# A change to a kernel

A Trainium2 kernel in raw Bass. Each change is traced through the code before it is run; then its result is given, and at the end why.

## The inputs

From the reference program:

~~~python
kernel_name = 'mk_seq_postln_d2_jaxref_r8_02b5e2'
~~~

The reference program's inputs, by name, type and shape:

~~~text
L0_attn_x: float32 [4, 256, 256]
L0_attn_wq: float32 [256, 256]
L0_attn_wk: float32 [256, 256]
L0_attn_wv: float32 [256, 256]
L0_attn_wo: float32 [256, 256]
L0_attn_fq1_w: float32 [16, 16]
L0_attn_fq1_b: float32 [16]
L0_attn_fq2_w: float32 [16, 16]
L0_attn_fq2_b: float32 [16]
L0_attn_fk1_w: float32 [16, 16]
L0_attn_fk1_b: float32 [16]
L0_attn_fk2_w: float32 [16, 16]
L0_attn_fk2_b: float32 [16]
L0_attn_norm_w: float32 [16]
L0_ffn_W_gate: float32 [16, 256]
L0_ffn_W_qkv: float32 [768, 256]
L1_attn_qkv_w: float32 [6144, 256]
L1_attn_out_w: float32 [256, 2048]
L1_attn_gate_w: float32 [2048, 256]
L1_attn_norm_w: float32 [2048]
L1_ffn_norm1_w: float32 [256]
L1_ffn_norm2_w: float32 [256]
L1_ffn_wq: float32 [256, 2048]
L1_ffn_wk: float32 [256, 512]
L1_ffn_wv: float32 [256, 512]
L1_ffn_wo: float32 [2048, 256]
L1_ffn_gate_w: float32 [256, 8]
L1_ffn_w1: float32 [8, 256, 512]
L1_ffn_w3: float32 [8, 256, 512]
L1_ffn_w2: float32 [8, 512, 256]
~~~

## The kernel

This version passes the check below. Parts that the changes do not touch are left out, as marked.

~~~python
from contextlib import ExitStack
import numpy as np
import concourse.bass as bass
from concourse import mybir
F32 = mybir.dt.float32
F32R = mybir.dt.float32r
BF16 = mybir.dt.bfloat16
ALU = mybir.AluOpType
ACT = mybir.ActivationFunctionType
X = mybir.AxisListType.X
P = 128
LEAD = 8
EPS = 1e-5
BATCH, SEQ, D = 4, 256, 256
TOK = BATCH * SEQ
NT = TOK // P
KD = D // P
# ... lines 18 to 23 left out
GROUP = HQ // HKV
EXPERTS, FF = 8, 512
C_IDENT = 0
C_TRI = C_IDENT + P
C_NEG = C_TRI + CAUSAL
C_PAR = C_NEG + CAUSAL
C_IOTA = C_PAR + 2
C_END = C_IOTA + 16
class Core:
# ... lines 33 to 38 stand in the diff
        self.ident = self.consts[:, C_IDENT:C_IDENT + P]
        self.tri = self.consts[:, C_TRI:C_TRI + CAUSAL]
        self.parity = self.consts[:, C_PAR:C_PAR + 2]
        self.iota = self.consts[:, C_IOTA:C_IOTA + 16]
        self.ident16 = self.tile(ctx, "ident16", [P, P], BF16)
        self.neg16 = self.tile(ctx, "neg16", [P, CAUSAL], BF16)
        self.warm16 = self.tile(ctx, "warm16", [P, 512], BF16)
        self.x = self.tile(ctx, "x", [P, NT, D])
        self.y = self.tile(ctx, "y", [P, NT, D])
        self.scratch = self.tile(ctx, "scratch", [P, NT, D])
        self.w_gated = self.tile(ctx, "w_gated", [P, KD, 3 * D + H0])
        self.wh_gated = self.tile(ctx, "wh_gated", [P, KD, 3 * D + H0], F32R)
        self.wl_gated = self.tile(ctx, "wl_gated", [P, KD, 3 * D + H0], F32R)
        self.xT = self.tile(ctx, "xT", [P, KD, TOK])
        self.xTh = self.tile(ctx, "xTh", [P, KD, TOK], F32R)
        self.xTl = self.tile(ctx, "xTl", [P, KD, TOK], F32R)
    def tile(self, ctx, name, shape, dt=F32):
# ... lines 56 to 61 stand in the diff
class Chain:
    def __init__(self, eng, sem, base=0):
        self.eng, self.sem, self.base, self.n = eng, sem, base, 0
    def __call__(self, ins):
        self.n += 1
        ins.then_inc(self.sem, 1)
        self.eng.wait_ge(self.sem, self.base + self.n)
def split_product(pe, out, wh, wl, xh, xl, ks):
    passes = [(wh, xl), (wl, xh), (wh, xh)]
    n = 0
    for k in ks:
        for w, x in passes:
            mm = pe.matmul(out, w(k), x(k), start=(n == 0), stop=(n == 3 * len(ks) - 1))
            n += 1
    return mm
def keep_warm(c, pe, out, n):
    for _ in range(n):
        pe.matmul(out, c.warm16[:, 0:P], c.warm16[:, 0:out.shape[1]], start=True, stop=True)
def layer0_linear_attention(c):
    nc, ps = c.nc, c.ps
    SLOTS = 2
    QUADS = 4
    PAD = 32
    with ExitStack() as ctx:
        def sb(name, shape, dt=F32):
            return c.tile(ctx, "a_" + name, shape, dt)
        w = sb("w", [P, 3, KD, D])
        wh = sb("wh", [P, 3, KD, D], F32R)
        wl = sb("wl", [P, 3, KD, D], F32R)
# ... lines 91 to 107 left out
        par_bias = sb("par_bias", [P, 2])
        x_in, x_in_2, w_in, loaded = c.sems(ctx, "a", "x_in x_in_2 w_in loaded")
        pe_sems = p_ps, map_ps, s_ps, pv_ps, o_turned, on_turned, wo_ps = c.sems(ctx, "a", "p_ps map_ps s_ps pv_ps o_turned on_turned wo_ps")
        dve_sems = x_split, w_hi, w_split, v_copied, qmap_ready, kmap_ready, sm_ready, sum_ready, var_ready, r_ready, on_ready, oT_ready, y_ready, bias_ready = c.sems(
            ctx, "a", "x_split w_hi w_split v_copied qmap_ready kmap_ready sm_ready sum_ready var_ready r_ready on_ready oT_ready y_ready bias_ready")
# ... lines 113 to 118 stand in the diff
            for n in range(2):
                half = slice(n * 512, (n + 1) * 512)
                sp.dma_start(c.xT[:, :, half], c.dram["xT"][:, :, half]).then_inc((x_in, x_in_2)[n], 16)
                if n == 0:
                    sp.dma_start(w[:], c.dram["w0"]).then_inc(w_in, 16)
            sp.dma_start(maps[:], c.dram["maps"]).then_inc(loaded, 16)
            sp.dma_start(vecs[:], c.dram["vecs"]).then_inc(loaded, 16)
            sp.dma_start(c.consts[:], c.dram["consts"]).then_inc(loaded, 16)
            sp.dma_start(wo[:], c.dram["wo0"]).then_inc(loaded, 16)
            sp.dma_start(c.x[:], c.dram["x"]).then_inc(loaded, 16)
            sp.dma_start(c.w_gated[:], c.dram["w_gated"]).then_inc(next_in, 16)
        @block.gpsimd
        def _(pool):
            pool.memset(c.warm16[:], 0.0).then_inc(zeroed, 1)
            pool.memset(v_pad[:], 0.0).then_inc(zeroed, 1)
            pool.memset(q_rows[:], 0.0).then_inc(zeroed, 1)
            pool.wait_ge(next_in, 16)
            pool.tensor_copy(c.wh_gated[:], c.w_gated[:]).then_inc(next_hi, 1)
            pool.wait_ge(next_hi, 1)
            pool.tensor_tensor(c.wl_gated[:], c.w_gated[:], c.wh_gated[:].bitcast(F32), ALU.subtract)
        @block.vector
        def _(dve):
            give_lead(dve, dve_sems)
            def low(n):
                half = slice(n * 512, (n + 1) * 512)
                dve.wait_ge(x_hi, LEAD + n + 1)
                dve.tensor_tensor(c.xTl[:, :, half], c.xT[:, :, half], c.xTh[:, :, half].bitcast(F32), ALU.subtract).then_inc(x_split, 1)
            low(0)
            dve.wait_ge(w_in, 16)
            for n in range(3):
                dve.tensor_copy(wh[:, n], w[:, n]).then_inc(w_hi, 1)
                dve.wait_ge(w_hi, LEAD + n + 1)
                dve.tensor_tensor(wl[:, n], w[:, n], wh[:, n].bitcast(F32), ALU.subtract).then_inc(w_split, 1)
                if n == 1:
                    low(1)
            dve.wait_ge(loaded, 16 * 5)
# ... lines 155 to 158 left out
            dve.wait_ge(p_ready, LEAD + 12)
            dve.wait_ge(zeroed, 2)
            with dve.Fori(0, BATCH // SLOTS) as i:
                def at(u):
                    return SLOTS * i + u
                def prepare(u):
                    dve.wait_ge(pv_ps, LEAD + QUADS * (SLOTS * i + u) - QUADS * SLOTS + QUADS)
                    dve.tensor_scalar(v_pad[:, u].rearrange("p t h r -> p (t h) r")[:, :, 0:HD0],
                                      v_all[:, bass.ds(at(u) * TPB, TPB), :].rearrange("p t (h d) -> p (t h) d", h=H0), 1.0, None, ALU.mult).then_inc(v_copied, 1)
# ... lines 168 to 187 left out
                def scale(u):
# ... lines 189 to 197 left out
                def add(u):
# ... lines 199 to 330 left out
                def turn(u):
                    pe.wait_ge(o_ready, LEAD + 2 * at(u) + 2)
                    pe.wait_ge(y_ready, LEAD + at(u))
                    for t in range(TPB):
                        for j in range(4):
                            mm = pe.transpose(ps[:, 1 + t, j * P:(j + 1) * P], o_sb[:, j // 2, j % 2 * SEQ + t * P:j % 2 * SEQ + (t + 1) * P], c.ident)
                        mm.then_inc(o_turned, 1)
# ... lines 338 to 374 left out
def normalise(c, tag, src, dst, rms=False, turned=None, weight=None, store=False, following=None, rms_too=None):
    nc, ps = c.nc, c.ps
    with ExitStack() as ctx:
        def sb(name, shape, dt=F32):
            return c.tile(ctx, f"{tag}_{name}", shape, dt)
        stats = sb("stats", [P, NT, 6])
        mv = sb("mv", [P, NT, 2])
        var = sb("var", [P, NT])
        sd = sb("sd", [P, NT])
        rstd = sb("rstd", [P, NT])
# ... lines 385 to 387 left out
        wcol = sb("wcol", [P, KD])
# ... lines 389 to 391 left out
        w_in, stat_done, mean_done, var_ready, sd_ready, rstd_ready, n_ready, turn_ps, hi_ready, lo_ready, stored = c.norm_sems
# ... lines 393 to 410 left out
        def _(dve):
# ... lines 412 to 444 left out
            if turned in ("split", "both"):
                for n in range(4):
                    half, k = n // 2, n % 2
                    dve.wait_ge(hi_ready, so["hi_ready"] + n + 1)
                    cols = slice(half * 512, (half + 1) * 512)
# ... lines 450 to 455 left out
        def _(act):
# ... lines 457 to 481 left out
        def _(pe):
            if turned:
                keep_warm(c, pe, ps[:, 7, :], 20)
            for n in range(4 if turned else 0):
                half, k = n // 2, n % 2
                pe.wait_ge(n_ready, so["n_ready"] + 4 * half + 4)
# ... lines 488 to 498 left out
def layer0_gated_attention(c, following):
    nc, ps = c.nc, c.ps
    QKV = 3 * D
    SLOTS = 2
# ... lines 503 to 505 left out
    with ExitStack() as ctx:
        def sb(name, shape, dt=F32):
            return c.tile(ctx, "g_" + name, shape, dt)
        wh, wl = c.wh_gated, c.wl_gated
        z_T = sb("z_T", [H0, TOK])
        gate = sb("gate", [P, 6, NT, H0])
        gstat = sb("gstat", [P, 6, NT])
        picked = sb("picked", [P, 2, H0, HD0])
# ... lines 514 to 518 left out
        q_T = sb("q_T", [P, SLOTS, KD, SEQ])
        v_seq = sb("v_seq", [P, SLOTS, TPB, PAD])
# ... lines 521 to 526 left out
        table = sb("table", [P, 1])
        pool_sems = (padded,) = c.sems(ctx, "g", "padded")
        pe_sems = z_ps, lg_ps, kv_ps, q_ps, kT_ps, s_ps, t_ps, pv_ps, o_turned = c.sems(
            ctx, "g", "z_ps lg_ps kv_ps q_ps kT_ps s_ps t_ps pv_ps o_turned")
        dve_sems = z_ready, picked_ps, k_ready, copied, nm_ready, pT_ready, rs_ready, o_scaled, kT_copied, chain = c.sems(
            ctx, "g", "z_ready picked_ps k_ready copied nm_ready pT_ready rs_ready o_scaled kT_copied chain")
        act_sems = z_copied, e_ready, q_ready, kT_ready, p_ready, o_ready = c.sems(ctx, "g", "z_copied e_ready q_ready kT_ready p_ready o_ready")
# ... lines 534 to 539 stand in the diff
            give_lead(pool, pool_sems)
            pool.memset(c.scratch[:], 0.0).then_inc(padded, 1)
            pool.memset(v_pad[:], 0.0).then_inc(padded, 1)
            pool.wait_ge(padded, LEAD + 2)
            pool.memset(v_pad[:, :, HD0:HD0 + 1], 1.0).then_inc(padded, 1)
# ... lines 545 to 547 left out
        def _(dve):
            give_lead(dve, dve_sems)
            link = Chain(dve, chain, LEAD)
            z, e, cand, one_hot, top_hot, eq = (gate[:, n] for n in range(6))
            nmax, esum, emax, erec, top, first = (gstat[:, n] for n in range(6))
            def wide(a):
                return a.unsqueeze(2).broadcast_to((P, NT, H0))
            dve.wait_ge(lg_ps, LEAD + 1)
            logits = ps[:, 0, 0:NT * H0].rearrange("p (t h) -> p t h", t=NT)
            link(dve.tensor_reduce(nmax, logits, X, ALU.max, negate=True))
            dve.tensor_tensor(z, logits, wide(nmax), ALU.add).then_inc(z_ready, 1)
# ... lines 559 to 569 left out
            for t in range(NT):
# ... lines 571 to 573 left out
                dve.tensor_tensor(picked[:, 1], kv[:, 1], top_hot[:, t, :].unsqueeze(2).broadcast_to((P, H0, HD0)), ALU.mult).then_inc(picked_ps, 1)
# ... lines 575 to 577 left out
                for par in range(2):
                    dst = k_pad[:, t, par, :].rearrange("p (g r) -> p g r", g=4)[:, :, par * HD0:(par + 1) * HD0]
                    dve.tensor_copy(dst, k_tok[:, t, :].unsqueeze(1).broadcast_to((P, 4, HD0))).then_inc(k_ready, 1)
            dve.wait_ge(padded, LEAD + 4)
            for n in range(4):
                half, par = n // 2, n % 2
                dve.wait_ge(kT_ps, LEAD + n + 1)
                for g in range(2, 4) if half else ():
                    rows = slice(32 * g, 32 * g + 32)
                    dve.tensor_copy(k_rows[rows, 2 * g + par, half * 512:(half + 1) * 512], ps[rows, 1 + n, :]).then_inc(kT_copied, 1)
# ... lines 588 to 617 left out
        def _(act):
# ... lines 619 to 696 left out
                def turn(n):
                    pe.wait_ge(p_ready, LEAD + ITEMS * i + n + 1)
                    pe.wait_ge(pT_ready, LEAD + ITEMS * i + n - 1)
                    for b in range(3):
                        mm = pe.transpose(ps[:, 3 + n % 2, b * P:(b + 1) * P], probs[:, n % 4, b * P:(b + 1) * P], c.ident)
                    mm.then_inc(t_ps, 1)
# ... lines 703 to 731 left out
class DecayWeights:
    PROJ = KD * 4 * P
    def __init__(self, c, ctx):
        def sb(name, shape, dt=F32):
            return c.tile(ctx, "d_" + name, shape, dt)
        self.c = c
        self.stage = sb("stage", [P, self.PROJ + D + 1])
        self.wh = sb("wh", [P, KD, 3 * P], F32R)
        self.wl = sb("wl", [P, KD, 3 * P], F32R)
# ... lines 741 to 744 left out
        self.nought = sb("nought", [P, 1])
        self.loaded, self.zeroed, self.w_hi, self.w_split, self.wo_scaled, self.wo_high, self.wo_split = c.sems(
            ctx, "d", "loaded zeroed w_hi w_split wo_scaled wo_high wo_split")
    def load(self, sp):
        sp.dma_start(self.stage[:], self.c.dram["w_decay"][0]).then_inc(self.loaded, 16)
    def split(self, pool, n):
        nought = self.nought[:].unsqueeze(1)
        stage = self.stage[:, 0:self.PROJ].rearrange("p (k n) -> p k n", k=KD)
        pool.tensor_tensor(self.wh[:], stage[:, :, 0:3 * P], nought.broadcast_to((P, KD, 3 * P)), ALU.add).then_inc(self.w_hi, 1)
        pool.tensor_tensor(self.wv[:], stage[:, :, 3 * P:], nought.broadcast_to((P, KD, P)), ALU.add)
        pool.wait_ge(self.w_hi, n)
        pool.tensor_tensor(self.wl[:], stage[:, :, 0:3 * P], self.wh[:].bitcast(F32), ALU.subtract).then_inc(self.w_split, 1)
# ... lines 757 to 770 left out
    nc, ps = c.nc, c.ps
    with ExitStack() as ctx:
        def sb(name, shape, dt=F32):
            return c.tile(ctx, "d_" + name, shape, dt)
        stage, wh, wl, wv, w_split = pre.stage, pre.wh, pre.wl, pre.wv, pre.w_split
# ... lines 776 to 783 left out
        gate = sb("gate", [P, TOK])
# ... lines 785 to 792 left out
        stage_in, decay_in = c.sems(ctx, "d", "stage_in decay_in")
        pe_sems = proj_ps, s_ps, pv_ps, op_ps = c.sems(ctx, "d", "proj_ps s_ps pv_ps op_ps")
        dve_sems = sm_ready, og_ready, qk_lo, out_lo = c.sems(ctx, "d", "sm_ready og_ready qk_lo out_lo")
        act_sems = evac, sq_ready, qk_hi, out_hi = c.sems(ctx, "d", "evac sq_ready qk_hi out_hi")
        pool_sems = (sq_added,) = c.sems(ctx, "d", "sq_added")
        zeroed, ss_ps, var_ready, sd_ready, rs_ready = c.sems(ctx, "d", "zeros ss_ps var_ready sd_ready rs_ready")
# ... lines 799 to 973 left out
        def sb(name, shape, dt=F32):
            return c.tile(ctx, "e_" + name, shape, dt)
        self.stage = sb("stage", [P, 1 + GROUP, KD, P])
        self.wh = sb("wh", [P, 1 + GROUP, KD, P], F32R)
        self.wl = sb("wl", [P, 1 + GROUP, KD, P], F32R)
# ... lines 979 to 982 left out
        self.loaded, self.tables_in, self.hi = c.sems(ctx, "e", "loaded tables_in hi")
        self.c = c
    def load(self, sp):
        dram = self.c.dram
# ... lines 987 to 991 left out
    def split(self, eng):
        eng.wait_ge(self.loaded, 32)
        eng.tensor_copy(self.wh[:], self.stage[:]).then_inc(self.hi, 1)
        eng.tensor_copy(self.wvh[:], self.wv[:]).then_inc(self.hi, 1)
        eng.wait_ge(self.hi, 2)
        eng.tensor_tensor(self.wl[:], self.stage[:], self.wh[:].bitcast(F32), ALU.subtract)
        eng.tensor_tensor(self.wvl[:], self.wv[:], self.wvh[:].bitcast(F32), ALU.subtract)
def layer1_grouped_attention(c, pre, spent):
    nc, ps = c.nc, c.ps
    PIECES = 1 + GROUP
    with ExitStack() as ctx:
        def sb(name, shape, dt=F32):
            return c.tile(ctx, "e_" + name, shape, dt)
        stage, wh, wl, rope = pre.stage, pre.wh, pre.wl, pre.rope
# ... lines 1006 to 1021 left out
        table = sb("table", [P, 1])
        stage_in, wo_in = c.sems(ctx, "e", "stage_in wo_in")
        pe_sems = proj_ps, v_ps, s_ps, t_ps, pv_ps, wo_ps = c.sems(ctx, "e", "proj_ps v_ps s_ps t_ps pv_ps wo_ps")
        dve_sems = w_hi, w_split, turned_ps, nm_ready, rs_ready, v_copied, pT_ready, wo_high, wo_split, o_low = c.sems(
            ctx, "e", "w_hi w_split turned_ps nm_ready rs_ready v_copied pT_ready wo_high wo_split o_low")
        act_sems = v_ready, p_ready, o_high = c.sems(ctx, "e", "v_ready p_ready o_high")
# ... lines 1028 to 1036 left out
        at = {key: n for n, key in enumerate(ring)}
        order = [r for r in ring if r[0] != "s"]
        first = [("k", 1), ("k", 0), ("q", 2 * GROUP), ("q", 2 * GROUP + 1)]
# ... lines 1040 to 1151 left out
        def _(act):
# ... lines 1153 to 1156 left out
            with act.Fori(0, HKV) as g:
                act.activation(table[:], c.iota[:, 0:1], ACT.Exp)
                for t in range(ITEMS + 3):
                    if t < ITEMS:
                        act.wait_ge(nm_ready, LEAD + 2 * (ITEMS * g + t) + 2)
                        act.wait_ge(t_ps, LEAD + ITEMS * g + t - 3)
                        bank = ps[:, 4 + at["s", t] % 2, :]
# ... lines 1164 to 1177 left out
        def _(pe):
# ... lines 1179 to 1184 left out
            def project_v(t):
                if t >= 2:
                    pe.wait_ge(v_ready, LEAD + t - 1)
                tok = slice(t * P, (t + 1) * P)
# ... lines 1189 to 1205 left out
            with pe.Fori(0, HKV) as g:
                for t in range(ITEMS + 4):
                    if t < ITEMS:
                        b = t % 4
                        if b == 0:
                            pe.wait_ge(roped, LEAD + len(first) + len(order) * g + 2 * (t // 4))
                        freed(pe, g, ("s", t))
                        bank, q = ps[:, 4 + at["s", t] % 2, :], q_T[:, t // 4 % 2, b * SEQ:(b + 1) * SEQ]
# ... lines 1214 to 1216 left out
                        pe.matmul(bank[:, P:CAUSAL], q[:, P:SEQ], keys, start=False, stop=True).then_inc(s_ps, 1)
                    if t in project_at:
                        key = project_at[t]
                        pe.wait_ge(w_split, LEAD + PIECES * g + (2 if t >= 4 * (GROUP - 1) else 0))
                        freed(pe, g, key)
                        project(key)
                    if t >= 4:
# ... lines 1224 to 1226 left out
                        for o, ws, ready in ((o_hi, (wo_lo, wo_hi), o_high), (o_lo, (wo_hi,), o_low)):
                            pe.wait_ge(ready, LEAD + ITEMS * g + u + 1)
                            for h in range(TPB):
                                for w in ws:
                                    mm = pe.matmul(ps[:, u % 4, h * D:(h + 1) * D], o[:, u % 2, h * P:(h + 1) * P], w[:, u // 4, :],
                                                   start=False, stop=False, skip_group_check=True)
                        mm.then_inc(wo_ps, 1)
                    if 2 <= t < ITEMS + 2:
# ... lines 1235 to 1237 left out
                        for n in range(3):
                            mm = pe.transpose(ps[:, 6, n * P:(n + 1) * P], probs[:, u % 4, n * P:(n + 1) * P], c.ident)
                        mm.then_inc(t_ps, 1)
                    if 3 <= t < ITEMS + 3:
                        u, b = t - 3, (t - 3) % 4
                        if u == 0:
                            pe.wait_ge(v_copied, LEAD + g + 1)
                        pe.wait_ge(pT_ready, LEAD + ITEMS * g + u + 1)
                        pe.wait_ge(o_low, LEAD + ITEMS * g + u)
# ... lines 1247 to 1332 stand in the diff
                link(dve.tensor_tensor(eq, values, wide(largest), ALU.is_equal))
                link(dve.scalar_tensor_tensor(cand, eq, -16.0, iota, ALU.mult, ALU.add))
                link(dve.tensor_reduce(first, cand, X, ALU.min))
                link(dve.tensor_tensor(hot, cand, wide(first), ALU.is_equal))
# ... lines 1337 to 1432 stand in the diff
        layer0_linear_attention(c)
        normalise(c, "n1", c.y, c.x, turned="split")
        with ExitStack() as held:
            decay = DecayWeights(c, held)
            layer0_gated_attention(c, decay)
            grouped = GroupedWeights(c, held)
            normalise(c, "n2", c.y, c.x, turned="both", following=grouped)
            layer1_decay_attention(c, decay, grouped)
# ... lines 1441 to 1450 stand in the diff
    ident = np.eye(P)
    key, q = np.mgrid[0:P, 0:P]
    tri = (q >= key).astype(np.float32)
    tri3 = np.concatenate([tri, np.ones((P, P)), tri], axis=1)
    neg = np.where(key <= q, 0.0, -1e30).T
    neg3 = np.concatenate([neg, np.zeros((P, P)), neg], axis=1)
    par = np.stack([(np.arange(P) // HD0 % 2 == n) * float(HD0) ** -0.5 for n in range(2)], axis=1)
    iota = np.tile(np.arange(16.0), (P, 1))
    return np.concatenate([ident, tri3, neg3, par, iota], axis=1).astype(np.float32)
# ... lines 1460 to 1476 left out
def kernel(**inputs):
# ... lines 1478 to 1518 left out
    dram = {}
    for name in arrays:
        arrays[name] = np.ascontiguousarray(arrays[name])
        dram[name] = nc.dram_tensor("in_" + name, arrays[name].shape, mybir.dt.from_np(arrays[name].dtype), kind="ExternalInput").ap()
# ... lines 1523 to 1526 left out
~~~

## The check

Each version is built for the chip and then run in the instruction-level simulator with its race detector on. The run must end, and the outputs must be finite and agree with the reference within bounds. A version can fail by a data race, a semaphore race, a deadlock, NaN or inf, wrong values, a read of memory that it has not written, or a refusal by the build. The simulator fills memory that was never written with NaN and refuses most reads of bytes that still belong to an earlier tile. The race detector takes semaphore waits and drains, with what follows from them, as order. Queue order serves between TensorE's matmuls and transposes, except in the row-tile case below; on another engine it does not order a compute instruction's write after an earlier compute instruction's read, whatever the distance. It also counts as data races, when nothing orders them, two engines on one PSUM bank and 32-partition quadrant, reads included; two matmuls from different row tiles of one tiling mode into one bank and quadrant; and two Pool instructions in which different Q7 cores both read or both write the same 16 partitions, the cores being counted from each operand's start partition. A wait on an engine's compute instruction covers its earlier compute instructions. Most reads of SBUF or PSUM bytes last written under another tensor's name are refused, padding included.

## Change 1, to the kernel above

~~~diff
--- before.py
+++ after.py
@@ -33,6 +33,7 @@
     def __init__(self, nc, dram, out, ctx):
         self.nc, self.dram, self.out, self.ctx = nc, dram, out, ctx
         self.ps = ctx.enter_context(nc.psum_tensor("ps", [P, 8, 512], F32))
+        self.spent = []
         self.norm_sems, self.norm_counts = None, dict.fromkeys(
             "w_in stat_done mean_done var_ready sd_ready rstd_ready n_ready turn_ps hi_ready lo_ready stored".split(), 0)
         self.consts = self.tile(ctx, "consts", [P, C_END])
@@ -56,6 +57,8 @@
         return ctx.enter_context(self.nc.sbuf_tensor(name, shape, dt))
     def sems(self, ctx, prefix, names):
         return [self.ctx.enter_context(self.nc.semaphore(f"{prefix}_{n}")) for n in names.split()]
+    def cleared_sems(self, names):
+        return [self.spent.pop(0) for _ in names.split()]
 def give_lead(eng, sems):
     for s in sems:
         eng.sem_inc(s, LEAD)
@@ -113,6 +116,7 @@
         act_sems = x_hi, p_ready, qrows_ready, second_q, second_k, o_ready, sq_ready, sd_ready = c.sems(
             ctx, "a", "x_hi p_ready qrows_ready second_q second_k o_ready sq_ready sd_ready")
         zeroed, next_in, next_hi = c.sems(ctx, "a", "zeroed next_in next_hi")
+        c.spent += [x_in, x_in_2, w_in, loaded, zeroed, next_in, next_hi, *pe_sems, *dve_sems, *act_sems]
         block = ctx.enter_context(nc.Block())
         @block.sync
         def _(sp):
@@ -534,6 +538,8 @@
         block = ctx.enter_context(nc.Block())
         @block.sync
         def _(sp):
+            for sem in c.spent:
+                sp.sem_clear(sem)
             following.load(sp)
         @block.gpsimd
         def _(pool):
@@ -1247,86 +1253,142 @@
                         out, s = ps[:, 7, 0:SEQ], probsT[:, u % 2, :]
                         pe.matmul(out, v[:, TPB * b, :], s[:, 0:SEQ], start=True, stop=False)
                         pe.matmul(out[:, P:SEQ], v[:, TPB * b + 1, :], s[:, SEQ:CAUSAL], start=False, stop=True).then_inc(pv_ps, 1)
-class ExpertWeights:
+TILE = 256
+TILES = (2 * TOK + EXPERTS * (TILE - 1)) // TILE
+SLOTS = TILES * TILE
+def need(eng, sem, value):
+    if value > 0:
+        eng.wait_ge(sem, value)
+class RoutedExperts:
     W1, W3, W2, WC = 0, KD * FF, 2 * KD * FF, 3 * KD * FF
     def __init__(self, c, ctx):
         def sb(name, shape, dt=F32):
             return c.tile(ctx, "f_" + name, shape, dt)
         self.c = c
-        self.stage = sb("stage", [P, self.WC])
-        self.wh = [sb(f"wh{n}", [P, self.WC], F32R) for n in range(2)]
-        self.wl = [sb(f"wl{n}", [P, self.WC], F32R) for n in range(2)]
+        self.rows = c.nc.dram_tensor("slot_rows", (SLOTS, D), F32).ap()
+        self.outs = c.nc.dram_tensor("slot_outs", (SLOTS, D), F32).ap()
         self.wg = sb("wg", [P, KD, EXPERTS])
         self.wgh = sb("wgh", [P, KD, EXPERTS], F32R)
         self.wgl = sb("wgl", [P, KD, EXPERTS], F32R)
-        self.nought = sb("nought", [P, 1])
-        self.loaded, self.rest_in, self.hi, self.w_hi, self.w_split, self.w2_split = c.sems(ctx, "f", "loaded rest_in hi w_hi w_split w2_split")
+        self.ones16 = sb("ones16", [P, P], BF16)
+        self.before16 = sb("before16", [P, P], BF16)
+        self.wcol = sb("wcol", [P, KD])
+        self.loaded, self.norm_in, self.rows_zeroed, self.hi, self.made = c.sems(ctx, "f", "loaded norm_in rows_zeroed hi made")
     def load(self, sp):
         sp.dma_start(self.wg[:], self.c.dram["w_router"]).then_inc(self.loaded, 16)
-        for start in (self.W1, self.W3, self.W2):
-            part = slice(start, start + KD * FF)
-            sp.dma_start(self.stage[:, part], self.c.dram["w_experts"][0][:, part]).then_inc(self.loaded if start == self.W1 else self.rest_in, 16)
-    def split(self, pool, slot, n, cols, done):
-        nought = self.nought[:].broadcast_to((P, cols.stop - cols.start))
-        pool.tensor_tensor(self.wh[slot][:, cols], self.stage[:, cols], nought, ALU.add).then_inc(self.w_hi, 1)
-        pool.wait_ge(self.w_hi, n)
-        pool.tensor_tensor(self.wl[slot][:, cols], self.stage[:, cols], self.wh[slot][:, cols].bitcast(F32), ALU.subtract).then_inc(done, 1)
+        sp.dma_start(self.wcol[:], self.c.dram["norm2"]).then_inc(self.norm_in, 16)
+        zeros = self.c.warm16[:].bitcast(F32).unsqueeze(1).broadcast_to((P, SLOTS // P, D))
+        sp.dma_start(self.rows.rearrange("(n p) d -> p n d", p=P), zeros).then_inc(self.rows_zeroed, 16)
     def prepare(self, pool):
-        pool.memset(self.nought[:], 0.0).then_inc(self.hi, 1)
+        pool.wait_ge(self.loaded, 16)
+        pool.tensor_copy(self.wgh[:], self.wg[:]).then_inc(self.hi, 1)
         pool.wait_ge(self.hi, 1)
-        pool.wait_ge(self.loaded, 32)
-        pool.tensor_copy(self.wgh[:], self.wg[:]).then_inc(self.hi, 1)
-        pool.wait_ge(self.hi, 2)
-        pool.tensor_tensor(self.wgl[:], self.wg[:], self.wgh[:].bitcast(F32), ALU.subtract)
-        self.split(pool, 0, 1, slice(self.W1, self.W1 + KD * FF), self.w_split)
+        pool.tensor_tensor(self.wgl[:], self.wg[:], self.wgh[:].bitcast(F32), ALU.subtract).then_inc(self.made, 1)
+        pool.memset(self.ones16[:], 1.0).then_inc(self.made, 1)
+        pool.tensor_tensor(self.before16[:], self.c.tri[:, 0:P], self.c.ident, ALU.subtract).then_inc(self.made, 1)
 def layer1_experts(c, pre):
     nc, ps = c.nc, c.ps
     W1, W3, W2, WC = pre.W1, pre.W3, pre.W2, pre.WC
     FT = FF // P
+    PARTS = (slice(W1, W3), slice(W3, W2), slice(W2, WC))
+    GATHERS = 4
     with ExitStack() as ctx:
         def sb(name, shape, dt=F32):
             return c.tile(ctx, "f_" + name, shape, dt)
-        stage, wh, wl, wgh, wgl, w_split, w2_split = pre.stage, pre.wh, pre.wl, pre.wgh, pre.wgl, pre.w_split, pre.w2_split
         z_T = sb("z_T", [EXPERTS, TOK])
-        lg = sb("lg", [P, 8, NT, EXPERTS])
+        lg = sb("lg", [P, 6, NT, EXPERTS])
+        hots = sb("hots", [P, 2, NT, EXPERTS])
+        hot16 = sb("hot16", [P, NT * EXPERTS], BF16)
         gs = sb("gs", [P, 8, NT])
-        weight = sb("weight", [P, EXPERTS, NT])
-        act1 = sb("act1", [P, 2, 512])
+        limit = sb("limit", [P, 16])
+        earlier = sb("earlier", [P, EXPERTS + 1, EXPERTS])
+        used = sb("used", [P, EXPERTS, 4])
+        used_before = sb("used_before", [P, EXPERTS + 1, EXPERTS * 4])
+        base = sb("base", [P, EXPERTS + 1])
+        slot_of = sb("slot_of", [P, NT, EXPERTS])
+        picked = sb("picked", [P, 2, NT, EXPERTS])
+        slot_f = sb("slot_f", [P, 2, NT])
+        expert_f = sb("expert_f", [1, TILES])
+        slots = sb("slots", [P, 2, NT], mybir.dt.int32)
+        ended = sb("ended", [1, TILES, EXPERTS])
+        expert_of = sb("expert_of", [1, TILES], mybir.dt.int32)
+        table = sb("table", [P, 1])
+        stage = [sb(f"stage{n}", [P, WC]) for n in range(2)]
+        wh = [sb(f"wh{n}", [P, WC], F32R) for n in range(2)]
+        wl = [sb(f"wl{n}", [P, WC], F32R) for n in range(2)]
+        rows = sb("rows", [P, TILES, 2, D])
+        xh, xl = (w[:].rearrange("p k n -> p (k n)")[:, 0:2 * KD * TILE].rearrange("p (a k t) -> p a k t", a=2, k=KD) for w in (c.wh_gated, c.wl_gated))
+        act1 = c.w_gated[:].rearrange("p k n -> p (k n)")[:, 0:1024].rearrange("p (a n) -> p a n", a=2)
         hid = sb("hid", [P, 2, 512])
-        hidh = sb("hidh", [P, 2, FT, 512], F32R)
-        hidl = sb("hidl", [P, 2, FT, 512], F32R)
-        (stage_in,) = c.sems(ctx, "f", "stage_in")
-        pe_sems = z_ps, lg_ps, a_ps, b_ps, o_ps = c.sems(ctx, "f", "z_ps lg_ps a_ps b_ps o_ps")
-        dve_sems = chain, d_ready, w_ready, h_ready, lo_ready, acc = c.sems(ctx, "f", "chain d_ready w_ready h_ready lo_ready acc")
-        act_sems = z_copied, ex_ready, silu_ready, hi_ready = c.sems(ctx, "f", "z_copied ex_ready silu_ready hi_ready")
+        hidh = sb("hidh", [P, 2, FT, TILE], F32R)
+        hidl = sb("hidl", [P, 2, FT, TILE], F32R)
+        back = [c.xT[:].rearrange("p k (a d) -> p (k a) d", d=D), c.scratch[:]]
+        stats = sb("stats", [P, NT, 6])
+        mv = sb("mv", [P, NT, 2])
+        var = sb("var", [P, NT])
+        sd = sb("sd", [P, NT])
+        rstd = sb("rstd", [P, NT])
+        stage_in = c.sems(ctx, "f", "stage_in0 stage_in1")
+        rows_in = c.sems(ctx, "f", "rows_in0 rows_in1 rows_in2")
+        back_in = c.sems(ctx, "f", " ".join(f"back_in{n}" for n in range(GATHERS)))
+        scattered, outs_in, stored = c.sems(ctx, "f", "scattered outs_in stored")
+        z_ps, lg_ps, rank_ps, t_ps, a_ps, b_ps, y_ps = c.cleared_sems("z_ps lg_ps rank_ps t_ps a_ps b_ps y_ps")
+        chain, hot_ready, slots_ready, expert_ready, d_ready, p_ready, w_split, x_low, h_ready, lo_ready, y_out, var_ready, rstd_ready, n_ready = c.cleared_sems(
+            "chain hot_ready slots_ready expert_ready d_ready p_ready w_split x_low h_ready lo_ready y_out var_ready rstd_ready n_ready")
+        z_copied, ex_ready, w_high, x_high, silu_ready, hi_ready, sd_ready = c.cleared_sems("z_copied ex_ready w_high x_high silu_ready hi_ready sd_ready")
         block = ctx.enter_context(nc.Block())
-        STEPS = 2 * 2 * FT
+        chunks = ((0, 1), (1, 5), (5, TILES))
+        def rows_landed(eng, j):
+            n = next(n for n, (first, last) in enumerate(chunks) if j < last)
+            eng.wait_ge(rows_in[n], 16)
         @block.sync
         def _(sp):
-            sp.wait_ge(w2_split, 1)
-            with sp.Fori(0, EXPERTS) as e:
-                sp.wait_ge(w_split, e + 2)
-                sp.dma_start(stage[:], c.dram["w_experts"][bass.ds(e + 1, 1)].rearrange("a p n -> p (a n)")).then_inc(stage_in, 16)
+            def load_weights(j):
+                if j >= 2:
+                    sp.wait_ge(w_split, 3 * (j - 2) + 3)
+                expert = sp.value_load(expert_of[0:1, j:j + 1], min_val=0, max_val=EXPERTS)
+                sp.dma_start(stage[j % 2][:], c.dram["w_experts"][bass.ds(expert, 1)].rearrange("a p n -> p (a n)")).then_inc(stage_in[j % 2], 16)
+            sp.wait_ge(expert_ready, 1)
+            load_weights(0)
+            load_weights(1)
+            sp.wait_ge(scattered, 16 * 2 * NT)
+            for n, (first, last) in enumerate(chunks):
+                sp.dma_start(rows[:, first:last].rearrange("p j h d -> p (j h) d"),
+                             pre.rows[first * TILE:last * TILE, :].rearrange("(n p) d -> p n d", p=P)).then_inc(rows_in[n], 16)
+            for j in range(TILES + 1):
+                if j + 2 < TILES:
+                    load_weights(j + 2)
+                if j >= 1:
+                    sp.wait_ge(y_out, j)
+                    sp.dma_start(pre.outs[(j - 1) * TILE:j * TILE, :].rearrange("(h p) d -> p h d", p=P), rows[:, j - 1]).then_inc(outs_in, 16)
+            for t in range(NT):
+                sp.wait_ge(n_ready, t + 1)
+                sp.dma_start(c.out[:, t, :], c.x[:, t, :]).then_inc(stored, 16)
+            sp.wait_ge(stored, 16 * NT)
         @block.gpsimd
         def _(pool):
-            pool.wait_ge(pre.rest_in, 32)
-            pre.split(pool, 0, 2, slice(W3, W3 + KD * FF), w_split)
-            pre.split(pool, 0, 3, slice(W2, W2 + KD * FF), w2_split)
-            with pool.Fori(0, EXPERTS // 2) as i:
-                for slot, expert in ((1, 1), (0, 2)):
-                    pool.wait_ge(o_ps, LEAD + 16 * i + 8 * (expert - 1))
-                    pool.wait_ge(stage_in, 32 * i + 16 * expert)
-                    pre.split(pool, slot, 2 * i + expert + 3, slice(0, WC), w_split)
+            pool.wait_ge(pre.rows_zeroed, 16)
+            pool.wait_ge(slots_ready, 1)
+            for t in range(NT):
+                for k in range(2):
+                    pool.indirect_dma_start(pre.rows, bass.IndirectOffsetOnAxis(slots[:, k, t:t + 1].bitcast(mybir.dt.uint32), 0), c.scratch[:, t, :], None).then_inc(scattered, 16)
+            pool.wait_ge(outs_in, 16 * TILES)
+            for t in range(NT):
+                for k in range(2):
+                    pool.indirect_dma_start(back[k][:, t, :], None, pre.outs, bass.IndirectOffsetOnAxis(slots[:, k, t:t + 1].bitcast(mybir.dt.uint32), 0)).then_inc(back_in[t * GATHERS // NT], 16)
         @block.vector
         def _(dve):
-            give_lead(dve, dve_sems)
-            link = Chain(dve, chain, LEAD)
-            logits, eq, cand, hot1, rest, hot2, w_1, w_2 = (lg[:, n] for n in range(8))
+            link = Chain(dve, chain)
+            logits, eq, cand, rest, w_1, w_2 = (lg[:, n] for n in range(6))
+            hot1, hot2 = hots[:, 0], hots[:, 1]
             m1, m2, first, diff, ex, den, p1, p2 = (gs[:, n] for n in range(8))
             def wide(a):
                 return a.unsqueeze(2).broadcast_to((P, NT, EXPERTS))
             iota = c.iota[:, 0:EXPERTS].unsqueeze(1).broadcast_to((P, NT, EXPERTS))
-            dve.wait_ge(lg_ps, LEAD + 1)
+            link(dve.tensor_scalar(limit[:], c.iota, float(TILE), None, ALU.mult))
+            link(dve.tensor_tensor(earlier[:], c.iota[:, 0:EXPERTS].unsqueeze(1).broadcast_to((P, EXPERTS + 1, EXPERTS)),
+                                   c.iota[:, 0:EXPERTS + 1].unsqueeze(2).broadcast_to((P, EXPERTS + 1, EXPERTS)), ALU.is_lt))
+            dve.wait_ge(lg_ps, 1)
             link(dve.tensor_copy(logits.rearrange("p t e -> p (t e)"), ps[:, 0, 0:NT * EXPERTS]))
             def best(values, largest, hot):
                 link(dve.tensor_reduce(largest, values, X, ALU.max))
@@ -1337,96 +1399,205 @@
             best(logits, m1, hot1)
             link(dve.scalar_tensor_tensor(rest, hot1, -1e30, logits, ALU.mult, ALU.add))
             best(rest, m2, hot2)
+            dve.tensor_tensor(hot16[:].rearrange("p (t e) -> p t e", e=EXPERTS), hot1, hot2, ALU.add).then_inc(hot_ready, 1)
             dve.tensor_tensor(diff, m2, m1, ALU.subtract).then_inc(d_ready, 1)
-            dve.wait_ge(ex_ready, LEAD + 1)
+            dve.wait_ge(rank_ps, 1)
+            link(dve.tensor_tensor(used[:], ps[:, 2, 0:EXPERTS].unsqueeze(2).broadcast_to((P, EXPERTS, 4)),
+                                   limit[:, 0:4].unsqueeze(1).broadcast_to((P, EXPERTS, 4)), ALU.is_gt))
+            link(dve.tensor_tensor(used_before[:].rearrange("p a (e j) -> p a e j", j=4), used[:].unsqueeze(1).broadcast_to((P, EXPERTS + 1, EXPERTS, 4)),
+                                   earlier[:].unsqueeze(3).broadcast_to((P, EXPERTS + 1, EXPERTS, 4)), ALU.mult))
+            link(dve.tensor_reduce(base[:], used_before[:], X, ALU.add))
+            link(dve.tensor_scalar(base[:], base[:], float(TILE), None, ALU.mult))
+            link(dve.tensor_tensor(slot_of[:], ps[:, 1, 0:NT * EXPERTS].rearrange("p (t e) -> p t e", e=EXPERTS),
+                                   base[:, 0:EXPERTS].unsqueeze(1).broadcast_to((P, NT, EXPERTS)), ALU.add))
+            link(dve.tensor_tensor(picked[:], hots[:], slot_of[:].unsqueeze(1).broadcast_to((P, 2, NT, EXPERTS)), ALU.mult))
+            link(dve.tensor_reduce(slot_f[:], picked[:], X, ALU.add))
+            dve.tensor_copy(slots[:], slot_f[:]).then_inc(slots_ready, 1)
+            link(dve.tensor_tensor(ended[:], base[0:1, 1:EXPERTS + 1].unsqueeze(1).broadcast_to((1, TILES, EXPERTS)),
+                                   limit[0:1, 0:TILES].unsqueeze(2).broadcast_to((1, TILES, EXPERTS)), ALU.is_le))
+            link(dve.tensor_reduce(expert_f[:], ended[:], X, ALU.add))
+            dve.tensor_copy(expert_of[:], expert_f[:]).then_inc(expert_ready, 1)
+            dve.wait_ge(ex_ready, 1)
             link(dve.tensor_scalar(den, ex, 1.0, None, ALU.add))
             link(dve.reciprocal(p1, den))
-            link(dve.tensor_tensor(p2, p1, ex, ALU.mult))
-            link(dve.tensor_tensor(w_1, hot1, wide(p1), ALU.mult))
-            link(dve.tensor_tensor(w_2, hot2, wide(p2), ALU.mult))
-            dve.tensor_tensor(weight[:].rearrange("p e t -> p t e"), w_1, w_2, ALU.add).then_inc(w_ready, 1)
+            dve.tensor_tensor(p2, p1, ex, ALU.mult).then_inc(p_ready, 1)
             for t in range(NT):
-                dve.tensor_tensor(c.y[:, t, :], c.y[:, t, :], c.x[:, t, :], ALU.add).then_inc(acc, 1)
-            dve.wait_ge(w_ready, LEAD + 1)
-            with dve.Fori(0, EXPERTS // 2) as i:
-                def down(s):
-                    for t in range(4):
-                        n = 4 * s + t
-                        tok = s % 2 * 4 + t
-                        dve.wait_ge(o_ps, LEAD + 16 * i + n + 1)
-                        dve.wait_ge(acc, LEAD + NT + 16 * i + n - 7)
-                        dve.scalar_tensor_tensor(c.y[:, tok, :], ps[:, 6 + n % 2, 0:D], weight[:, bass.ds(2 * i + s // 2, 1), tok:tok + 1].rearrange("p a b -> p (a b)"),
-                                                 c.y[:, tok, :], ALU.mult, ALU.add).then_inc(acc, 1)
-                for n in range(STEPS):
-                    s, f = n // FT, n % FT
-                    dve.wait_ge(b_ps, LEAD + STEPS * i + n + 1)
-                    dve.wait_ge(silu_ready, LEAD + STEPS * i + n + 1)
-                    dve.wait_ge(hi_ready, LEAD + STEPS * i + n - 1)
-                    dve.tensor_tensor(hid[:, n % 2, :], act1[:, n % 2, :], ps[:, 4 + n % 2, :], ALU.mult).then_inc(h_ready, 1)
-                    dve.wait_ge(hi_ready, LEAD + STEPS * i + n + 1)
-                    dve.tensor_tensor(hidl[:, s % 2, f, :], hid[:, n % 2, :], hidh[:, s % 2, f, :].bitcast(F32), ALU.subtract).then_inc(lo_ready, 1)
-                    if s >= 1 and f == FT - 1:
-                        down(s - 1)
-                down(3)
+                last = dve.tensor_tensor(c.y[:, t, :], c.y[:, t, :], c.x[:, t, :], ALU.add)
+            link(last)
+            def weight_low(j, part):
+                dve.wait_ge(w_high, 3 * j + part + 1)
+                cols = PARTS[part]
+                dve.tensor_tensor(wl[j % 2][:, cols], stage[j % 2][:, cols], wh[j % 2][:, cols].bitcast(F32), ALU.subtract).then_inc(w_split, 1)
+            def row_low(j):
+                for k in range(KD):
+                    dve.wait_ge(x_high, KD * j + k + 1)
+                    dve.scalar_tensor_tensor(xl[:, j % 2, k, :], ps[:, 6 + j % 2, k * TILE:(k + 1) * TILE], pre.wcol[:, k:k + 1],
+                                             xh[:, j % 2, k, :].bitcast(F32), ALU.mult, ALU.subtract).then_inc(x_low, 1)
+            def gate(n):
+                dve.wait_ge(b_ps, n + 1)
+                dve.wait_ge(silu_ready, n + 1)
+                need(dve, hi_ready, n - 1)
+                dve.tensor_tensor(hid[:, n % 2, :], act1[:, n % 2, :], ps[:, 2 + n % 2, :], ALU.mult).then_inc(h_ready, 1)
+            def hidden_low(n):
+                j, g = n // 2, n % 2
+                dve.wait_ge(hi_ready, n + 1)
+                need(dve, y_ps, j - 1)
+                dve.tensor_tensor(hidl[:, j % 2, 2 * g:2 * g + 2, :].rearrange("p f t -> p (f t)"), hid[:, n % 2, :],
+                                  hidh[:, j % 2, 2 * g:2 * g + 2, :].rearrange("p f t -> p (f t)").bitcast(F32), ALU.subtract).then_inc(lo_ready, 1)
+            def leave(j):
+                dve.wait_ge(y_ps, j + 1)
+                dve.tensor_copy(rows[:, j].rearrange("p h d -> p (h d)"), ps[:, 4 + j % 2, :]).then_inc(y_out, 1)
+            for part in range(3):
+                weight_low(0, part)
+            row_low(0)
+            for j in range(TILES):
+                if j >= 1:
+                    hidden_low(2 * j - 1)
+                gate(2 * j)
+                if j + 1 < TILES:
+                    weight_low(j + 1, 0)
+                hidden_low(2 * j)
+                if j + 1 < TILES:
+                    weight_low(j + 1, 1)
+                if j >= 1:
+                    leave(j - 1)
+                if j + 1 < TILES:
+                    row_low(j + 1)
+                    weight_low(j + 1, 2)
+                gate(2 * j + 1)
+            hidden_low(2 * TILES - 1)
+            leave(TILES - 1)
+            dve.wait_ge(p_ready, 1)
+            per = NT // GATHERS
+            for g in range(GATHERS):
+                tiles = range(per * g, per * (g + 1))
+                two = slice(per * g, per * (g + 1))
+                dve.wait_ge(back_in[g], 16 * 2 * per)
+                for k, p in enumerate((p1, p2)):
+                    for t in tiles:
+                        done = dve.scalar_tensor_tensor(c.y[:, t, :], back[k][:, t, :], p[:, t:t + 1], c.y[:, t, :], ALU.mult, ALU.add)
+                    link(done)
+                for t in tiles:
+                    done = dve.bn_stats(stats[:, t, :], c.y[:, t, :])
+                link(done)
+                for t in tiles:
+                    done = dve.bn_aggr(mv[:, t, :], stats[:, t, :])
+                link(done)
+                dve.tensor_scalar(var[:, two], mv[:, two, 1], EPS, None, ALU.add).then_inc(var_ready, 1)
+                dve.wait_ge(sd_ready, g + 1)
+                dve.reciprocal(rstd[:, two], sd[:, two]).then_inc(rstd_ready, 1)
+                dve.wait_ge(rstd_ready, g + 1)
+                for t in tiles:
+                    dve.tensor_scalar(c.x[:, t, :], c.y[:, t, :], mv[:, t, 0:1], rstd[:, t:t + 1], ALU.subtract, ALU.mult).then_inc(n_ready, 1)
         @block.scalar
         def _(act):
-            give_lead(act, act_sems)
             for n in range(2):
-                act.wait_ge(z_ps, LEAD + n + 1)
+                act.wait_ge(z_ps, n + 1)
                 act.activation(z_T[:, n * 512:(n + 1) * 512], ps[0:EXPERTS, n, :], ACT.Copy).then_inc(z_copied, 1)
-            act.wait_ge(d_ready, LEAD + 1)
+            act.wait_ge(d_ready, 1)
             act.activation(gs[:, 4], gs[:, 3], ACT.Exp).then_inc(ex_ready, 1)
-            with act.Fori(0, EXPERTS // 2) as i:
-                for n in range(STEPS):
-                    s, f = n // FT, n % FT
-                    act.wait_ge(a_ps, LEAD + STEPS * i + n + 1)
-                    act.wait_ge(h_ready, LEAD + STEPS * i + n - 1)
-                    act.activation(act1[:, n % 2, :], ps[:, 2 + n % 2, :], ACT.Silu).then_inc(silu_ready, 1)
-                    act.wait_ge(h_ready, LEAD + STEPS * i + n + 1)
-                    act.wait_ge(o_ps, LEAD + 16 * i + 4 * s - 4)
-                    act.activation(hidh[:, s % 2, f, :], hid[:, n % 2, :], ACT.Copy).then_inc(hi_ready, 1)
+            act.activation(table[:], c.iota[:, 0:1], ACT.Silu)
+            def weight_high(j, part):
+                act.wait_ge(stage_in[j % 2], 16 * (j // 2 + 1))
+                if part < 2:
+                    need(act, b_ps, 2 * (j - 1))
+                else:
+                    need(act, y_ps, j - 1)
+                act.activation(wh[j % 2][:, PARTS[part]], stage[j % 2][:, PARTS[part]], ACT.Copy).then_inc(w_high, 1)
+            def row_high(j):
+                act.wait_ge(t_ps, j + 1)
+                need(act, b_ps, 2 * (j - 1))
+                for k in range(KD):
+                    act.activation(xh[:, j % 2, k, :], ps[:, 6 + j % 2, k * TILE:(k + 1) * TILE], ACT.Copy, scale=pre.wcol[:, k:k + 1]).then_inc(x_high, 1)
+            def silu(n):
+                act.wait_ge(a_ps, n + 1)
+                need(act, h_ready, n - 1)
+                act.activation(act1[:, n % 2, :], ps[:, n % 2, :], ACT.Silu).then_inc(silu_ready, 1)
+            def hidden_high(n):
+                j, g = n // 2, n % 2
+                act.wait_ge(h_ready, n + 1)
+                need(act, y_ps, j - 1)
+                act.activation(hidh[:, j % 2, 2 * g:2 * g + 2, :].rearrange("p f t -> p (f t)"), hid[:, n % 2, :], ACT.Copy).then_inc(hi_ready, 1)
+            for part in range(3):
+                weight_high(0, part)
+            act.wait_ge(pre.norm_in, 16)
+            row_high(0)
+            for j in range(TILES):
+                if j >= 1:
+                    hidden_high(2 * j - 1)
+                silu(2 * j)
+                if j + 1 < TILES:
+                    weight_high(j + 1, 0)
+                hidden_high(2 * j)
+                if j + 1 < TILES:
+                    weight_high(j + 1, 1)
+                    row_high(j + 1)
+                    weight_high(j + 1, 2)
+                silu(2 * j + 1)
+            hidden_high(2 * TILES - 1)
+            act.activation(table[:], c.iota[:, 0:1], ACT.Sqrt)
+            per = NT // GATHERS
+            for g in range(GATHERS):
+                act.wait_ge(var_ready, g + 1)
+                act.activation(sd[:, per * g:per * (g + 1)], var[:, per * g:per * (g + 1)], ACT.Sqrt).then_inc(sd_ready, 1)
         @block.tensor
         def _(pe):
-            give_lead(pe, pe_sems)
+            pe.wait_ge(pre.made, 3)
             for n in range(2):
                 half = slice(n * 512, (n + 1) * 512)
-                split_product(pe, ps[0:EXPERTS, n, :], lambda k: wgh[:, k, :], lambda k: wgl[:, k, :],
+                split_product(pe, ps[0:EXPERTS, n, :], lambda k: pre.wgh[:, k, :], lambda k: pre.wgl[:, k, :],
                               lambda k: c.xTh[:, k, half], lambda k: c.xTl[:, k, half], range(KD)).then_inc(z_ps, 1)
             keep_warm(c, pe, ps[:, 2, :], 8)
-            pe.wait_ge(z_copied, LEAD + 2)
+            pe.wait_ge(z_copied, 2)
             for t in range(NT):
                 mm = pe.transpose(ps[:, 0, t * EXPERTS:(t + 1) * EXPERTS], z_T[:, t * P:(t + 1) * P], c.ident[0:EXPERTS, 0:EXPERTS])
             mm.then_inc(lg_ps, 1)
-            pe.wait_ge(w_split, 2)
-            with pe.Fori(0, EXPERTS // 2) as i:
-                def up(s):
-                    e, half = s // 2, slice(s % 2 * 512, (s % 2 + 1) * 512)
-                    if s % 2 == 0:
-                        pe.wait_ge(w_split, 2 * i + e + 2)
-                    for f in range(FT):
-                        n = FT * s + f
-                        for base, bank, used, done in ((W1, 2, silu_ready, a_ps), (W3, 4, h_ready, b_ps)):
-                            pe.wait_ge(used, LEAD + STEPS * i + n - 1)
-                            at = [slice(base + k * FF + f * P, base + k * FF + (f + 1) * P) for k in range(KD)]
-                            split_product(pe, ps[:, bank + n % 2, :], lambda k: wh[e][:, at[k]], lambda k: wl[e][:, at[k]],
-                                          lambda k: c.xTh[:, k, half], lambda k: c.xTl[:, k, half], range(KD)).then_inc(done, 1)
-                def down(s):
-                    e = s // 2
-                    if s == 0:
-                        pe.wait_ge(w2_split, 1)
-                    pe.wait_ge(lo_ready, LEAD + STEPS * i + FT * (s + 1))
-                    for t in range(4):
-                        n = 4 * s + t
-                        pe.wait_ge(acc, LEAD + NT + 16 * i + n - 1)
-                        split_product(pe, ps[:, 6 + n % 2, 0:D], lambda f: hidh[:, s % 2, f, t * P:(t + 1) * P],
-                                      lambda f: hidl[:, s % 2, f, t * P:(t + 1) * P],
-                                      lambda f: wh[e][:, W2 + f * D:W2 + (f + 1) * D], lambda f: wl[e][:, W2 + f * D:W2 + (f + 1) * D],
-                                      range(FT)).then_inc(o_ps, 1)
-                for s in range(4):
-                    up(s)
-                    if s >= 1:
-                        down(s - 1)
-                down(3)
+            pe.wait_ge(hot_ready, 1)
+            for t in range(NT):
+                pe.matmul(ps[:, 2, 0:EXPERTS], pre.ones16[:], hot16[:, t * EXPERTS:(t + 1) * EXPERTS], start=(t == 0), stop=(t == NT - 1))
+            rank = ps[:, 1, 0:NT * EXPERTS]
+            pe.matmul(rank, pre.before16[:], hot16[:], start=True, stop=False, skip_group_check=True)
+            for s in range(1, NT):
+                mm = pe.matmul(rank[:, s * EXPERTS:], pre.ones16[:], hot16[:, 0:(NT - s) * EXPERTS], start=False, stop=(s == NT - 1), skip_group_check=True)
+            mm.then_inc(rank_ps, 1)
+            keep_warm(c, pe, ps[:, 5, :], 60)
+            def turn(j):
+                rows_landed(pe, j)
+                need(pe, x_low, KD * (j - 1))
+                for k in range(KD):
+                    for h in range(2):
+                        at = k * TILE + h * P
+                        mm = pe.transpose(ps[:, 6 + j % 2, at:at + P], rows[:, j, h, k * P:(k + 1) * P], c.ident)
+                mm.then_inc(t_ps, 1)
+            def up(j, g):
+                n = 2 * j + g
+                for part, bank, freed, done in ((0, 0, silu_ready, a_ps), (1, 2, h_ready, b_ps)):
+                    pe.wait_ge(w_split, 3 * j + part + 1)
+                    pe.wait_ge(x_low, KD * (j + 1))
+                    need(pe, freed, n - 1)
+                    for f in range(2):
+                        at = [PARTS[part].start + k * FF + (2 * g + f) * P for k in range(KD)]
+                        mm = split_product(pe, ps[:, bank + n % 2, f * TILE:(f + 1) * TILE], lambda k: wh[j % 2][:, at[k]:at[k] + P],
+                                           lambda k: wl[j % 2][:, at[k]:at[k] + P], lambda k: xh[:, j % 2, k, :], lambda k: xl[:, j % 2, k, :], range(KD))
+                    mm.then_inc(done, 1)
+            def down(j):
+                pe.wait_ge(w_split, 3 * j + 3)
+                pe.wait_ge(lo_ready, 2 * j + 2)
+                need(pe, y_out, j - 1)
+                for h in range(2):
+                    tok = slice(h * P, (h + 1) * P)
+                    mm = split_product(pe, ps[:, 4 + j % 2, h * D:(h + 1) * D], lambda f: hidh[:, j % 2, f, tok], lambda f: hidl[:, j % 2, f, tok],
+                                       lambda f: wh[j % 2][:, W2 + f * D:W2 + (f + 1) * D], lambda f: wl[j % 2][:, W2 + f * D:W2 + (f + 1) * D], range(FT))
+                mm.then_inc(y_ps, 1)
+            turn(0)
+            for j in range(TILES):
+                up(j, 0)
+                if j >= 1:
+                    down(j - 1)
+                if j + 1 < TILES:
+                    turn(j + 1)
+                up(j, 1)
+            down(TILES - 1)
 def build(nc, dram, out):
     with ExitStack() as ctx:
         c = Core(nc, dram, out, ctx)
@@ -1441,10 +1612,9 @@
             normalise(c, "n3", c.y, c.x, turned="split", weight=dram["norm1"], rms_too=c.scratch)
             layer1_grouped_attention(c, grouped, decay)
         with ExitStack() as held:
-            experts = ExpertWeights(c, held)
+            experts = RoutedExperts(c, held)
             normalise(c, "n5", c.y, c.scratch, rms=True, turned="split", weight=dram["norm2"], following=experts)
             layer1_experts(c, experts)
-        normalise(c, "n6", c.y, c.x, store=True)
 def blocks(wT):
     return np.ascontiguousarray(wT.reshape(wT.shape[0] // P, P, wT.shape[1]).transpose(1, 0, 2))
 def constants():
~~~

### Trace

1. The diff in order.
 - `Core`: adds `spent` and `cleared_sems`, which pops old semaphores.
 - Linear attention: appends its semaphores to `c.spent`.
 - Gated attention: SP clears every one before `following.load(sp)`.
 - `RoutedExperts` replaces `ExpertWeights`: two DRAM tensors, `ones16`, `before16`, `wcol`, five semaphores.
 - `layer1_experts`: routing tables, SP weight loads by `value_load`, Pool scatters and gathers, per-tile loops on banks 0-7, and the last norm in place of the `n6` call.
 - `build`: the class name changes and `n6` goes.

2. Constants. `TILES` is (2048 + 8*255)//256 = 4088//256 = 15, and `SLOTS` is 3840. The sum of ceil(count/256) is at most 15, so every slot fits. `limit` has 16 columns and `limit[0:1, 0:TILES]` uses 15. `used` compares a count with 0, 256, 512, 768, and a count is at most 1024, so four columns are enough.

3. Do the popped semaphores suffice, and are they clean? `spent` holds 7+7+14+8 = 36, and the pops take 7+14+7 = 28. SP clears them inside the gated block, two blocks after their last use, and the new uses come several blocks later. The new code drops `give_lead` and counts from 0, with `Chain(dve, chain)` at base 0. New allocations number 5+12 = 17 against 6+16 = 22 before, so the total falls. The names fit the counts.

4. SBUF. `Core` holds about 73,480 bytes per partition with H0 = 8. Big new tiles: `stage` 24,576, `wh`/`wl` 49,152, `rows` 30,720, `hid` 4,096, `hidh`/`hidl` 16,384, together 124,928. Small ones: 712 in `RoutedExperts`; `z_T` 4,096, `lg` 1,536, `used_before` 1,152 and the rest bring 10,048. The sum is 209,168. The Trainium skill gives about 208 KiB usable, which leaves about 3,600 bytes; rounding some thirty small tiles up to 32 bytes stays under that.

5. Routing values. `before16` is `tri` minus `ident`, true where q > key, so the first rank matmul counts earlier tokens in the tile. The trip with s adds `ones16` over tile t-s into `rank[:, s*EXPERTS:]`, s = 1..7, in bank 1 with `start=False`. Only the first starts, so the sums hold. `base[:, a]` sums tiles of experts before a, times 256. `expert_of` can reach 8 on an unused tile; the removed code read `bass.ds(e + 1, 1)` with e = 7, so entry 8 exists.

6. Banks in routing. PE writes z to banks 0 and 1, ACT copies them, and `z_copied` 2 stands before the transposes into bank 0 and the rank into bank 1. DVE reads banks 1 and 2 after `rank_ps`; PE then goes to banks 5 and 6. Its next write to bank 0 or 2 is `up(0, 0)`, after `w_split` 1, which DVE posts after those reads. No overlap there.

7. DRAM. The zero DMA covers 30*128 = 3840 rows from `warm16`, and Pool waits `rows_zeroed` 16 before scattering. SP waits `scattered` 256 before loading `rows`. The scatters write distinct rows, given distinct slots. Pool waits `outs_in` 240 before gathering into `xT` and `scratch`; the chain back through `y_out`, `rows_in` and `scattered` also puts the scatter reads of `scratch` first. How the detector sees the address range of an indirect write is not shown.

8. Weight buffers. Does ACT overwrite `wh[j % 2]` while in use? For j = 2, parts 0 and 1 wait `b_ps` 2, which `up(0, 1)` posts; PE had waited `w_split` for those parts, so the DVE reads are past too. Part 2 waits `y_ps` 1, from `down(0)`. At j = 14 the values are 26 and 13, the last uses by tile 12. SP refills `stage` after `w_split` 3*(j-2)+3, which follows both readers. Closed.

9. The transposed rows. `turn(j)` fills one bank, `ps[:, 6 + j % 2, ...]`, columns 0-511: k = 0 at 0-255, k = 1 at 256-511. ACT runs `row_high`:
 `act.wait_ge(t_ps, j + 1)`, then for k in 0, 1 an activation from `ps[:, 6 + j % 2, k * TILE:(k + 1) * TILE]` with `.then_inc(x_high, 1)`.
 DVE runs `row_low`: `dve.wait_ge(x_high, KD * j + k + 1)`, then `scalar_tensor_tensor` reading the same slice of the same bank.
 Is DVE's read with k = 0 ordered against ACT's read with k = 1?

10. By hand for j = 0, KD = 2. ACT's k = 0 raises `x_high` to 1. DVE, waiting for 1, begins to read bank 6 columns 0-255. ACT's k = 1 follows with no wait between and reads bank 6 columns 256-511, all 128 partitions. Nothing makes DVE wait for `x_high` 2 before k = 0, and nothing makes ACT wait for `x_low` 1 before k = 1. At j = 7 the wait is 15 and ACT posts 16 from bank 7: the same. At j = 14 the waits are 29 and 30 on bank 6. Fifteen tiles repeat it.

11. Does separation by columns help? The Trainium skill's PSUM page says that ScalarE and VectorE reads of one bank and quadrant collide even on disjoint columns, and the check counts reads. An SBUF-only view would allow this, but both sources are in PSUM. The pair stays open.

12. Other banks, briefly. `gate` and `silu` read different banks, 2+n%2 and n%2. PE rewrites them after `h_ready` or `silu_ready` at n-1. `leave` reads bank 4+j%2 after `y_ps` j+1, and `down` waits `y_out` j-1. `turn` waits `x_low` KD*(j-1), which covers both readers of the bank's earlier tile.

13. Does an earlier stop or deadlock come first? At j = 0, ACT does its weights, then needs `t_ps` 1 from `turn(0)`, which needs only the rows. DVE's weight splits need `w_high`, and PE then needs `x_low` 2. This progresses to step 10's point. In the tail, `back_in` waits 64 per group, and each group has two tiles and four gathers of 16.

14. Weighing. Space, counts, routing and slot reuse close on the page; indirect addressing carries some risk. The ACT and DVE reads of bank 6 are unordered on every schedule and come at the first tile, before any output. A data race in PSUM is the forecast.

Verdict before the run: it fails with a data race (chance of passing: 6 in 100).

### Result

The version failed with a data race.

~~~text
PsumBankConflict: PSUM bank conflict (core 0): DVE READ(ps) and the earlier Activation READ(ps) both use PSUM bank 6, partitions 0-31, and nothing orders them: the earlier instruction is Activation instruction #830 and engine DVE is only synchronized with Activation instructions through #829.
Prior Instruction I-6550 : ACT Activation out=[dt.float32r@wh_gated_set+256:[[1568, 128], [1, 256]]] in=[dt.float32@ps_set+3328:[[4096, 128], [1, 256]], 0, dt.float32@f_wcol_set+1:[[2, 128], [1, 1]], 0] func=ActivationFunctionType.Copy  update:S[a_on_ready]++1
Current Instruction I-6078 : DVE TensorScalarPtr wait:S[a_on_ready]>=1 out=[dt.float32r@wl_gated_set:[[1568, 128], [1, 256]]] in=[dt.float32@ps_set+3072:[[4096, 128], [1, 256]], dt.float32@f_wcol_set:[[2, 128], [1, 1]], dt.float32@wh_gated_set:[[1568, 128], [1, 256]]] op0=AluOpType.mult reverse0=False op1=AluOpType.subtract reverse1=False apply_transpose=False is_tensor_scalar_addr=False is_scalar_tensor_tensor=True is_tensor_tensor_scan=False negate_second_output=False  update:S[a_x_split]++1
~~~

## Trying a fix

Step 10 found this fault. Activation #830 is `row_high`'s k = 1 read, offset 3328; the DVE read, offset 3072, is `row_low`'s k = 0, whose wait of 1 on `a_on_ready`, the reused `x_high`, covers only #829. DVE must wait for both posts.

~~~diff
--- before.py
+++ after.py
@@ -1431,5 +1431,5 @@
             def row_low(j):
                 for k in range(KD):
-                    dve.wait_ge(x_high, KD * j + k + 1)
+                    dve.wait_ge(x_high, KD * (j + 1))
                     dve.scalar_tensor_tensor(xl[:, j % 2, k, :], ps[:, 6 + j % 2, k * TILE:(k + 1) * TILE], pre.wcol[:, k:k + 1],
                                              xh[:, j % 2, k, :].bitcast(F32), ALU.mult, ALU.subtract).then_inc(x_low, 1)
~~~

`row_high(j)` posts `x_high` up to KD * (j + 1) without waiting for `x_low`, so the later wait cannot deadlock and puts both ACT reads before either DVE read. `turn(j + 2)` still waits for `x_low`, which now follows all four. No space or count changes. The gate, hidden and leave paths recount as ordered. The remaining risk is a fault beyond the first tile: the tail's gathers, or wrong values. Chance of passing: 77 in 100.

The patched version passed the check.

The run confirms step 10's fault and the cure: both ACT reads of a tile end before DVE's first read of that bank, and the later tiles and the tail pass the check too; it was not run on a chip. It gives up the overlap of DVE's k = 0 piece with ACT's k = 1 piece, two reads that one bank does not allow together. The printed lines show no second place to mend.

## Why change 1 failed

The check counts two engines on one PSUM bank and 32-partition quadrant as a race when nothing orders them, reads included, and step 11 gives the chip's side. In the removed expert loop ACT read the `a_ps` results from banks 2 and 3 and DVE the `b_ps` results from banks 4 and 5, so the two shared none there.

A chip is exposed too: the Trainium skill's PSUM page measured such reads raising `PSUM_COLLISION`, with wrong data.

The trace in hindsight. Steps 9 to 11 decided it, and they hold.

One false number: step 4's "about 73,480 bytes per partition with H0 = 8", where H0 stands on a left-out line. The message gives `wh_gated_set` a row of 1568 elements, so 2 * (768 + H0) is 1568 and H0 is 16. The three gated tiles take 18,816 bytes, `Core` 73,672, the total 209,360, and about 3,400 bytes remain; the conclusion holds.

The patched version's pass shows that the tiles fit and that the check reports no race in the indirect transfers; how the detector sees their address ranges, step 7's doubt, is still not shown.

To carry over. When one engine releases pieces of a PSUM bank one at a time to another, check whether it still reads or writes the same bank and quadrant for its next piece; separate columns do not separate the accesses.
